# A change to a kernel

A Trainium2 kernel in Tile for eight cores. Each change is traced through the code before it is run; then its result is given, and at the end why.

## The inputs

From the reference program:

~~~python
kernel_name = 'mk_cond_seq_d2_seqx_r4_20015c'
~~~

The reference program's inputs, by name, type and shape, before any split over the cores:

~~~text
x: bfloat16 [8, 512, 288]
cond_1152: bfloat16 [8, 288]
L0_cond_P: bfloat16 [288, 64]
L0_cond_W: bfloat16 [2016, 288]
L0_cond_b: bfloat16 [2016]
L1_cond_w_adaln: bfloat16 [288, 1728]
L1_cond_b_adaln: bfloat16 [1728]
L1_cond_w_qkv: bfloat16 [288, 864]
L1_cond_b_qkv: bfloat16 [864]
L1_cond_w_proj: bfloat16 [288, 288]
L1_cond_b_proj: bfloat16 [288]
L1_cond_w_gate: bfloat16 [288, 4]
L1_cond_w1: bfloat16 [4, 288, 1152]
L1_cond_b1: bfloat16 [4, 1152]
L1_cond_w2: bfloat16 [4, 1152, 288]
L1_cond_b2: bfloat16 [4, 288]
~~~

## The kernel

This version passes the check below. Parts that the changes do not touch are left out, as marked.

~~~python
import numpy as np
from concourse import mybir
import concourse.bass as bass
F = mybir.dt.float32
BF = mybir.dt.bfloat16
H = mybir.dt.float16
I32 = mybir.dt.int32
A = mybir.AluOpType
AF = mybir.ActivationFunctionType
AX = mybir.AxisListType
PSUM = bass.MemoryType.PSUM
C8 = ("core_a", "core_b", "hbm")
NEWTON = 5
PRE = 3
N16 = 7
N32 = 2
SQ = 6
SHIFT = 40.0
SWEEP = 1.6
def input_shard_spec():
    return {"x": (C8, None, None), "L0_cond_W": (C8, None), "L0_cond_b": (C8,)}
def _consts():
    import ml_dtypes
    u = np.triu(np.ones((64, 64)), 1)
    e = np.eye(64)
    c = np.concatenate([e, -u - 0.5 * e, -3.0 * e, u, -0.5 * u, e / 24.0], axis=1).astype(np.float32)
    i = np.arange(64)
    idx = i * (127 - i) // 2 - i
    return np.eye(128).astype(ml_dtypes.bfloat16), c, idx.astype(np.int32).reshape(64, 1)
def kernel(tc, ins, outs):
    nc = tc.nc
    V, S, T, G, SY = nc.vector, nc.scalar, nc.tensor, nc.gpsimd, nc.sync
    inp_, cnp, idxnp = _consts()
    ident_dram = nc.inline_tensor(inp_, name="kident")
    cdram = nc.inline_tensor(cnp, name="kconsts")
    idram = nc.inline_tensor(idxnp, name="kidx")
    mm = T.matmul
    x_in, cond_in = ins["x"], ins["cond_1152"]
    vdram = nc.dram_tensor("vflat", [8, 252], F, kind="Internal")
    with tc.tile_pool(name="res", bufs=1) as res, tc.tile_pool(name="wk", bufs=2) as wk:
        fr_pool = tc.tile_pool(name="fr", bufs=1)
        fr = fr_pool.__enter__()
        cond_sb = fr.tile([8, 288], BF, name="cond_sb")
        S.dma_start(out=cond_sb[:], in_=cond_in[:, :])
        identb = res.tile([128, 128], BF, name="identb")
        SY.dma_start(out=identb[:], in_=ident_dram[:, :])
        W_sb = fr.tile([126, 2, 288], BF, name="W_sb")
        S.dma_start(out=W_sb[:], in_=ins["L0_cond_W"][:, :].rearrange("(t p) c -> p t c", p=126))
        P_sb = res.tile([96, 3, 64], BF, name="P_sb")
        SY.dma_start(out=P_sb[:], in_=ins["L0_cond_P"][:, :].rearrange("(c p) d -> p c d", p=96))
        cst = res.tile([64, 384], F, name="cst")
        SY.dma_start(out=cst[:], in_=cdram[:, :])
        bL0 = fr.tile([1, 252], BF, name="bL0")
        SY.dma_start(out=bL0[:], in_=ins["L0_cond_b"][:].rearrange("(o f) -> o f", o=1))
        idx = res.tile([64, 1], I32, name="idx")
        SY.dma_start(out=idx[:], in_=idram[:, :])
# ... lines 57 to 69 stand in the diff
        V.memset(bk_r[:], 0.0)
        V.memset(bk_r[:, :, 18:19], 1.0)
        V.memset(bq_r[:, :, 18:19], -SHIFT * 18.0 ** 0.5)
        bqkv = ins["L1_cond_b_qkv"]
        SY.dma_start(out=bq_r[:, :, 0:18], in_=bqkv[0:288].rearrange("(g j d) -> g j d", g=4, j=4))
# ... lines 75 to 84 stand in the diff
        SY.dma_start(out=wgr[:], in_=ins["L1_cond_w_gate"][256:288, :])
        b1_r = fr.tile([36, 128], BF, name="b1_r")
        SY.dma_start(out=b1_r[:], in_=ins["L1_cond_b1"][:, :].rearrange("e (m p) -> (e m) p", p=128))
        b2_sb = res.tile([4, 288], BF, name="b2_sb")
        SY.dma_start(out=b2_sb[:], in_=ins["L1_cond_b2"][:, :])
        w1_sb = res.tile([128, 2, 4, 1152], BF, name="w1_sb")
        w1r = res.tile([96, 4, 1152], BF, name="w1r")
        w2_sb = res.tile([128, 36, 288], BF, name="w2_sb")
        idf = cst[0:64, 0:64]
        cmask = cst[0:64, 64:128]
        idm3 = cst[0:64, 128:192]
        mU = cst[0:64, 192:256]
        mL = cst[0:64, 256:320]
        id24 = cst[0:64, 320:384]
        nhalf = res.tile([128, 4], F, name="nhalf")
        V.memset(nhalf[:], -0.5)
        ones1 = res.tile([1, 128], BF, name="ones1")
        V.memset(ones1[:], 1.0)
        twos1 = fr.tile([1, 8], BF, name="twos1")
        V.memset(twos1[:], 2.0)
        identh = res.tile([128, 128], H, name="identh")
        V.tensor_copy(identh[:], identb[:])
        wqk = res.tile([128, 3, 2, 16, 32], BF, name="wqk")
        va = res.tile([128, 4, 16, 20], H, name="va")
        x_rot = res.tile([128, 4, 288], F, name="x_rot")
        hT = res.tile([128, 3, 512], H, name="hT")
        G.memset(hT[96:128, :, :], 0.0)
        q_sb = res.tile([128, 4, 512], H, name="q_sb")
        k_sb = res.tile([128, 4, 512], H, name="k_sb")
        on = res.tile([128, 4, 288], H, name="on")
        x1 = res.tile([128, 4, 288], F, name="x1")
        modc = res.tile([128, 12], F, name="modc")
        b1c = res.tile([128, 36], F, name="b1c")
        zcol = res.tile([96, 1], F, name="zcol")
        V.memset(zcol[:], 0.0)
# ... lines 120 to 127 stand in the diff
        ones_f = res.tile([128, 1], F, name="ones_f")
        V.memset(ones_f[:], 1.0)
        hd = 18.0 ** -0.5
        ET = mybir.EngineType
        R = {}
        def mod_columns(psp, tag, stage, **kw):
            mc = psp.tile([128, 6], F, name="mc_ps", tag=tag, **kw)
            for vi in range(2):
# ... lines 136 to 153 stand in the diff
            else:
                V.tensor_copy(modc[:, 6:8], mc[:, 0:2])
                V.tensor_copy(modc[0:96, 8:9], mc[0:96, 2:3])
# ... lines 157 to 167 stand in the diff
            rs = pool.tile([128, 4], F, name="rs", bufs=1)
            nb = pool.tile([128, 4], F, name="nb", bufs=1)
            xh = pool.tile([128, 4, 288], H, name="xh", bufs=1)
            for b in range(2):
                for c in (2 * b, 2 * b + 1):
                    V.bn_stats(out=st[:, c, :], in_=x_rot[:, c, :])
                    V.bn_aggr(out=mv[:, c, :], in_=st[:, c, :])
                V.tensor_scalar(out=rs[:, 2 * b:2 * b + 2], in0=mv[:, 2 * b:2 * b + 2, 1], scalar1=1e-6, scalar2=None, op0=A.add)
                G.tensor_tensor(out=rs[:, 2 * b:2 * b + 2], in0=rs[:, 2 * b:2 * b + 2], in1=nhalf[:, 0:2], op=A.pow)
            for b in range(2):
                c0, c1 = 2 * b, 2 * b + 1
                V.scalar_tensor_tensor(out=nb[:, c1:c1 + 1], in0=mv[:, c1, 0:1], scalar=-1.0, in1=rs[:, c1:c1 + 1],
                                       op0=A.mult, op1=A.mult)
                V.tensor_scalar(out=xh[:, c0, :], in0=x_rot[:, c0, :], scalar1=mv[:, c0, 0:1], scalar2=rs[:, c0:c0 + 1],
                                op0=A.subtract, op1=A.mult)
                S.activation(xh[:, c1, :], x_rot[:, c1, :], AF.Identity, scale=rs[:, c1:c1 + 1], bias=nb[:, c1:c1 + 1])
            if mods:
                mods(0)
            for b in range(2):
                tp = psp.tile([96, 3, 256], H, name=f"tp{b}", tag=tags[b])
                for c in range(2):
                    for k in range(3):
                        T.transpose(out=tp[:, k, 128 * c:128 * c + 128], in_=xh[:, 2 * b + c, 96 * k:96 * k + 96], identity=identh[:])
                for k in range(3):
                    dst = hT[0:96, k, 256 * b:256 * b + 256]
                    if b == 0:
                        S.activation(dst, tp[:, k, :], AF.Identity, scale=modc[0:96, 3 + k:4 + k], bias=modc[0:96, k:k + 1])
                    else:
                        V.tensor_scalar(out=dst, in0=tp[:, k, :], scalar1=modc[0:96, 3 + k:4 + k],
                                        scalar2=modc[0:96, k:k + 1], op0=A.mult, op1=A.add)
        with tc.tile_pool(name="p1", bufs=2) as p1, \
             tc.tile_pool(name="ps1", bufs=1, space=PSUM) as ps1:
            def stt(out, in0, sc_, in1, op1=A.add):
                V.scalar_tensor_tensor(out=out, in0=in0, scalar=sc_, in1=in1, op0=A.mult, op1=op1)
            plan = []
            seq = [0]
            def at(t, fn):
                plan.append((t, seq[0], fn))
                seq[0] += 1
            def silu2(rows, src_t, nm):
                th = p1.tile([rows, 288], F, name=nm + "th", bufs=1)
                S.activation(th[:], src_t[:], AF.Tanh, scale=0.5)
                o = p1.tile([rows, 288], H, name=nm + "o", bufs=1)
                V.scalar_tensor_tensor(out=o[:], in0=th[:], scalar=1.0, in1=src_t[:], op0=A.add, op1=A.mult)
                return o
            def v_a():
                R["sc"] = silu2(8, cond_sb, "sc")
            def v_b():
                wt_ps = ps1.tile([96, 3, 256], BF, name="wt_ps", tag="mi")
                for k in range(3):
                    for t in range(2):
                        T.transpose(out=wt_ps[:, k, 126 * t:126 * t + 126], in_=W_sb[:, t, 96 * k:96 * k + 96],
                                    identity=identb[0:126, 0:126])
                WT = p1.tile([96, 3, 252], BF, name="WT", bufs=1)
                S.copy(WT[:], wt_ps[:, :, 0:252])
# ... lines 223 to 225 left out
                scT = p1.tile([96, 3, 8], H, name="scT", bufs=1)
                V.tensor_copy(scT[:], sct_ps[:])
                R["WT"], R["scT"] = WT, scT
            def v_c():
                v_ps = ps1.tile([8, 252], F, name="v_ps", tag="mi")
                for k in range(3):
                    mm(v_ps[:], lhsT=R["scT"][:, k, :], rhs=R["WT"][:, k, :], start=(k == 0), stop=False)
                mm(v_ps[:], lhsT=twos1[0:1, :], rhs=bL0[:], start=False, stop=True)
                vs = res.tile([8, 252], F, name="vs")
                S.copy(vs[:], v_ps[:])
                R["vs"] = vs
            def v_d():
# ... lines 238 to 243 left out
                G.indirect_dma_start(out=Au[:, 1:64], out_offset=None,
                                     in_=vdram[:, :].rearrange("r (f o) -> (r f) o", o=1),
                                     in_offset=bass.IndirectOffsetOnAxis(ap=idx[:, 0:1], axis=0),
                                     bounds_check=2015 - 62)
                R["Au"] = Au
                for k in range(3):
                    G.tensor_copy(wqk[0:96, k, :, :, 0:18], wqkv[0:96, k, 0:576].rearrange("p (t h d) -> p t h d", t=2, h=16))
            def p_early():
                G.memset(wqk[:], 0.0)
            def p_late():
                G.memset(va[:], 1.0)
# ... lines 255 to 260 left out
            def n_gram():
# ... lines 262 to 266 left out
                V.tensor_tensor_reduce(out=junk[:], in0=g_ps[:], in1=idf, op0=A.mult, op1=A.add,
                                       scale=1.0, scalar=0.0, accum_out=dg[:])
# ... lines 269 to 271 left out
                G.tensor_tensor(out=dsc[:], in0=dg[:], in1=nhalf[0:64, 0:1], op=A.pow)
                R["G"], R["dsc"] = G_sb, dsc
            def n_pt():
# ... lines 275 to 278 left out
                S.copy(PT[:], pt_ps[:])
                R["PTh"] = p1.tile([64, 64], H, name="PTh", bufs=1)
                G.tensor_copy(R["PTh"][:], PT[:, 0:64])
                R["PT"] = PT
            def n_init():
# ... lines 284 to 287 left out
                mm(gd_ps[:], lhsT=R["G"][:], rhs=X[:], start=True, stop=True)
# ... lines 289 to 301 left out
            def n_h2(half=False):
                def f():
# ... lines 304 to 310 left out
                    S.copy(Mn[:], m_ps[:])
                    if half:
                        R["Xh"] = p1.tile([64, 64], H, name="Xh", bufs=1)
                        R["Ch"] = p1.tile([64, 64], H, name="Ch", bufs=1)
                        S.copy(R["Xh"][:], x_ps[:])
                        V.tensor_copy(R["Ch"][:], Cn[:])
                    Xn = p1.tile([64, 64], F, name="Xn", tag="X", bufs=3)
                    S.copy(Xn[:], x_ps[:])
                    R["X"], R["C"], R["M"] = Xn, Cn, Mn
                return f
            def w_early_a():
# ... lines 322 to 324 left out
                S.copy(R["XTh"][:], xt_ps[:])
            def w_early_b():
# ... lines 327 to 330 left out
                S.copy(R["wah"][:], w_ps[:])
            def n_xt(nm):
                def f():
# ... lines 334 to 336 left out
                    S.copy(XT[:], xt_ps[:])
                    R[nm] = XT
                return f
            def n_w(nm, full):
                def f():
# ... lines 342 to 346 left out
                    S.copy(WWh[:], w_ps[:])
                    R[nm + "h"] = WWh
                    if full:
                        WW = p1.tile([64, 128], F, name="WW", bufs=1)
                        S.copy(WW[:], w_ps[:])
# ... lines 352 to 356 left out
            def x_t(k):
                def f():
# ... lines 359 to 363 left out
                    S.copy(R["xT"][:, k, :], xt[:])
# ... lines 365 to 376 left out
            def n_check():
                d_ = p1.tile([64, 64], F, name="mchk", bufs=1)
                G.tensor_tensor(out=d_[:], in0=R["M"][:], in1=idm3, op=A.subtract)
                G.tensor_tensor(out=d_[:], in0=d_[:], in1=idf, op=A.subtract)
                G.tensor_tensor(out=d_[:], in0=d_[:], in1=d_[:], op=A.mult)
# ... lines 382 to 400 left out
            def sweep(key, lowout, last=False, ahead=None):
                def f():
# ... lines 403 to 416 left out
                    V.tensor_tensor_reduce(out=jk[:], in0=src[:, 0:64], in1=idf, op0=A.mult, op1=A.add,
                                           scale=0.5, scalar=-0.5, accum_out=v_[:])
# ... lines 419 to 443 left out
            def e_a():
# ... lines 445 to 447 left out
                G.tensor_copy(w1_sb[0:1, 0, :, 0:1], Au[0:1, 1:5].rearrange("p (e o) -> p e o", o=1))
                G.tensor_copy(w1r[:, 0, 0:1], zcol[:])
                G.tensor_copy(w2_sb[0:1, 0:36:9, 0:1], Au[0:1, 1:5].rearrange("p (e o) -> p e o", o=1))
                for e in range(4):
                    SY.dma_start(out=w1_sb[:, :, e, :], in_=ins["L1_cond_w1"][e, 0:256].rearrange("(k p) n -> p k n", p=128))
                for r in range(3):
                    SY.dma_start(out=w1r[32 * r:32 * r + 32, :, :], in_=ins["L1_cond_w1"][:, 256:288, :].rearrange("e p n -> p e n"))
                for e in range(4):
                    SY.dma_start(out=w2_sb[:, 9 * e:9 * e + 9, :], in_=ins["L1_cond_w2"][e].rearrange("(m p) n -> p m n", p=128))
# ... lines 457 to 463 left out
            def e_b():
# ... lines 465 to 468 left out
                S.copy(B2[:], e_ps[:, 0:64])
                R["B2"] = B2
            def e_c():
# ... lines 472 to 476 left out
                S.copy(B34[:], e_ps[:])
# ... lines 478 to 481 left out
                B3 = B34[:, 0:64]
                B2q = p1.tile([64, 64], F, name="B2q", bufs=1)
                B2e = p1.tile([64, 64], F, name="B2e", bufs=1)
                B3o = p1.tile([64, 64], F, name="B3o", bufs=1)
                S.activation(B2q[:], B2[:], AF.Copy, scale=1.0 / 720)
                S.activation(B2e[:], B2[:], AF.Copy, scale=0.5)
                S.activation(B3o[:], B3, AF.Copy, scale=1.0 / 6)
                G.tensor_tensor(out=q1[:], in0=B2q[:], in1=id24, op=A.add)
                G.tensor_tensor(out=e0[:], in0=B2e[:], in1=idf, op=A.add)
                G.tensor_tensor(out=o0[:], in0=B3o[:], in1=B[:], op=A.add)
                G.tensor_tensor(out=LL[:, 0:64], in0=e0[:], in1=o0[:], op=A.add)
                G.tensor_tensor(out=LL[:, 64:128], in0=e0[:], in1=o0[:], op=A.subtract)
                R["B34"], R["q1"], R["LL"] = B34, q1, LL
            def e_d1():
                B, B34, q1 = R["B"], R["B34"], R["q1"]
                B3, B4 = B34[:, 0:64], B34[:, 64:128]
                qe = p1.tile([64, 64], F, name="qe", bufs=1)
                qo = p1.tile([64, 64], F, name="qo", bufs=1)
                QQ = p1.tile([64, 128], F, name="QQ", bufs=1)
                stt(qo[:], B3, 120.0 / 5040, B[:])
                stt(qe[:], B4, 1.0 / 40320, q1[:])
                stt(QQ[:, 0:64], qo[:], 1.0 / 120, qe[:])
                stt(QQ[:, 64:128], qo[:], -1.0 / 120, qe[:])
                R["QQ"] = QQ
            def e_d2():
                e_ps = ps1.tile([64, 128], F, name="e_ps2", tag="ex")
                mm(e_ps[:], lhsT=R["B34"][:, 64:128], rhs=R["QQ"][:], start=True, stop=True)
                RR = p1.tile([64, 128], F, name="RR", tag="RR")
                V.tensor_tensor(out=RR[:], in0=e_ps[:], in1=R["LL"][:], op=A.add)
                R["RR"] = RR
            def e_q(last):
                def f():
                    RR = R["RR"]
                    e_ps = ps1.tile([64, 128], F, name="e_ps3", tag="ex")
                    if not last:
                        mm(e_ps[:, 0:64], lhsT=RR[:, 64:128], rhs=RR[:, 0:64], start=True, stop=True)
                    mm(e_ps[:, 64:128], lhsT=RR[:, 0:64], rhs=RR[:, 64:128], start=True, stop=True)
                    if last:
                        FT = res.tile([64, 64], F, name="FT")
                        V.tensor_tensor(out=FT[:], in0=e_ps[:, 64:128], in1=idf, op=A.subtract)
                        R["FT"] = FT
                    else:
                        RRn = p1.tile([64, 128], F, name="RRn", tag="RR")
                        S.copy(RRn[:], e_ps[:])
                        R["RR"] = RRn
                return f
            at(22.96, e_a)
            at(24.25, e_b)
            at(24.4, e_c)
            at(25.95, e_d1)
            at(27.52, e_d2)
            te = 29.12
            for q in range(SQ):
# ... lines 535 to 544 stand in the diff
                T.transpose(out=bc_ps[:, 0:4], in_=bq_r[:].rearrange("g j d -> g (j d)"), identity=identb[0:4, 0:4])
                T.transpose(out=bc_ps[:, 4:8], in_=bk_r[:].rearrange("g j d -> g (j d)"), identity=identb[0:4, 0:4])
                S.activation(bcol[:, 0:4], bc_ps[:, 0:4], AF.Copy, scale=hd)
                S.copy(bcol[:, 4:8], bc_ps[:, 4:8])
            def a_b1():
                b1_ps = ps1.tile([128, 36], BF, name="b1_ps", tag="mi2")
                T.transpose(out=b1_ps[:], in_=b1_r[:], identity=identb[0:36, 0:36])
                S.copy(b1c[:], b1_ps[:])
            def a_bv():
# ... lines 554 to 561 stand in the diff
            def a_g(v6, gt, k):
                def f():
# ... lines 564 to 579 stand in the diff
            at(29.2, a_bv)
            def x_y(k):
                def f():
                    if k == 0:
                        R["yps"] = ps1.tile([64, 512], F, name="y_ps", tag="ch")
                    mm(R["yps"][:], lhsT=P_sb[:, k, :], rhs=R["xT"][:, k, :], start=(k == 0), stop=(k == 2))
                    if k == 2:
                        R["Y0"] = res.tile([64, 512], H, name="Y0")
                        S.copy(R["Y0"][:], R["yps"][:])
                return f
            def x_z():
                X5b = p1.tile([64, 64], H, name="X5b", bufs=1)
                S.copy(X5b[:], R["wb"][:])
                z_ps = ps1.tile([64, 512], F, name="z_ps", tag="mi2")
                mm(z_ps[:], lhsT=X5b[:], rhs=R["Y0"][:], start=True, stop=True)
                zT = p1.tile([64, 512], H, name="zT", bufs=1)
                S.copy(zT[:], z_ps[:])
                R["zT"] = zT
            def x_u(hh):
                def f():
                    if hh == 0:
                        R["UT"] = p1.tile([64, 288], H, name="UT", bufs=1)
                    ut_ps = ps1.tile([64, 144], F, name="ut_ps", tag="ch2")
                    mm(ut_ps[:], lhsT=R["wb"][:], rhs=R["PT"][:, 144 * hh:144 * hh + 144], start=True, stop=True)
                    S.copy(R["UT"][:, 144 * hh:144 * hh + 144], ut_ps[:])
                return f
            for k in range(3):
                at((27.54, 30.76, 33.96)[k], x_y(k))
            at(37.2, x_z)
            at(25.96, x_u(0))
            at(27.6, x_u(1))
            def x_pre(c):
                def f():
                    r_ps = ps1.tile([128, 288], F, name="r_ps", tag=("ch", "ch2", "mi", "mi2")[c])
                    mm(r_ps[:], lhsT=identb[:], rhs=x_sb[:, c, :], start=True, stop=False)
                    R.setdefault("rps", []).append(r_ps)
                return f
            def x_rotate():
                for c in range(1, 4):
                    x_pre(c)()
                sg0 = p1.tile([64, 1], F, name="sg0", bufs=1)
                sg = p1.tile([64, 1], F, name="sg", bufs=1)
                V.tensor_scalar(out=sg0[:], in0=state["v"][:], scalar1=-0.5, scalar2=-2.0, op0=A.is_ge, op1=A.mult)
                FTs = p1.tile([64, 64], H, name="FTs", bufs=1)
                stt(FTs[:], R["FT"][:], sg0[:, 0:1], R["FT"][:])
                V.tensor_scalar(out=sg[:], in0=sg0[:], scalar1=1.0, scalar2=None, op0=A.add)
                fv_ps = ps1.tile([64, 288], F, name="fv_ps", tag="sw")
                mm(fv_ps[:], lhsT=FTs[:], rhs=R["UT"][:], start=True, stop=True)
                FV = p1.tile([64, 288], H, name="FV", bufs=1)
                V.tensor_scalar(out=FV[:], in0=fv_ps[:], scalar1=sg[:, 0:1], scalar2=None, op0=A.mult)
                for c in range(4):
                    mm(R["rps"][c][:], lhsT=R["zT"][:, 128 * c:128 * c + 128], rhs=FV[:], start=False, stop=True)
                    S.copy(x_rot[:, c, :], R["rps"][c][:])
                layernorm1(p1, ps1, ("xp", "ex"), mods)
                n_check2()
                dv = p1.tile([64, 2], F, name="dv", bufs=1)
                V.tensor_tensor(out=dv[:, 0:1], in0=state["v"][:], in1=state["vp"][:], op=A.subtract)
                V.tensor_scalar(out=dv[:, 1:2], in0=state["v"][:], scalar1=0.5, scalar2=None, op0=A.add)
                V.tensor_tensor(out=dv[:], in0=dv[:], in1=dv[:], op=A.mult)
                V.tensor_scalar(out=dv[:, 0:1], in0=dv[:, 0:1], scalar1=9.0, scalar2=1e-13, op0=A.mult, op1=A.add)
# ... lines 640 to 646 stand in the diff
            with tc.manual_schedule(engines={ET.PE, ET.Activation, ET.DVE, ET.Pool}):
                for _, _, fn in sorted(plan, key=lambda p: (p[0], p[1])):
                    fn()
        def exact_rotation(pf, psf):
            big = 1e15
            Wm = pf.tile([64, 128], F, name="Wm")
            Uf = pf.tile([64, 64], F, name="Uf")
            Lf = pf.tile([64, 64], F, name="Lf")
            tm = pf.tile([64, 64], F, name="tm")
            vf = pf.tile([64, 1], F, name="vf")
            hf = pf.tile([64, 1], F, name="hf")
            rf = pf.tile([64, 1], F, name="rf")
            def clamp(out, in_):
                V.tensor_scalar(out=out, in0=in_, scalar1=big, scalar2=-big, op0=A.min, op1=A.max)
            def sweeps(shift):
                V.memset(Uf[:], 0.0)
                V.memset(Lf[:], 0.0)
                with tc.For_i(0, 66, 1):
                    s_ps = psf.tile([64, 128], F, name="sf")
                    mm(s_ps[:], lhsT=idf, rhs=Wm[:], start=True, stop=False)
                    mm(s_ps[:, 0:64], lhsT=Lf[:], rhs=Uf[:], start=False, stop=False)
                    mm(s_ps[:, 64:128], lhsT=Uf[:], rhs=Lf[:], start=False, stop=True)
                    V.tensor_tensor_reduce(out=tm[:], in0=s_ps[:, 0:64], in1=idf, op0=A.mult, op1=A.add,
                                           scale=0.5, scalar=(-0.5 if shift else 0.0), accum_out=vf[:])
                    if shift:
                        V.tensor_scalar(out=hf[:], in0=vf[:], scalar1=-0.5, scalar2=vf[:, 0:1], op0=A.is_ge, op1=A.add)
                    else:
                        V.tensor_copy(hf[:], vf[:])
                    V.reciprocal(rf[:], hf[:])
                    clamp(rf[:], rf[:])
                    clamp(Uf[:], s_ps[:, 0:64])
                    V.tensor_tensor(out=Uf[:], in0=Uf[:], in1=mU, op=A.mult)
                    V.tensor_scalar(out=Lf[:], in0=s_ps[:, 64:128], scalar1=rf[:, 0:1], scalar2=None, op0=A.mult)
                    clamp(Lf[:], Lf[:])
                    V.tensor_tensor(out=Lf[:], in0=Lf[:], in1=mL, op=A.mult)
            V.tensor_copy(Wm[:, 0:64], R["G"][:])
            V.tensor_copy(Wm[:, 64:128], R["G"][:])
            sweeps(False)
            dsf = pf.tile([64, 1], F, name="dsf")
            V.tensor_scalar(out=dsf[:], in0=vf[:], scalar1=2.0, scalar2=None, op0=A.mult)
            G.tensor_tensor(out=dsf[:], in0=dsf[:], in1=nhalf[0:64, 0:1], op=A.pow)
            def product(lhsT, rhs, out):
                q_ps = psf.tile([64, 64], F, name="qf", bufs=2)
                mm(q_ps[:], lhsT=lhsT, rhs=rhs, start=True, stop=True)
                V.tensor_copy(out, q_ps[:])
            Y = pf.tile([64, 64], F, name="Yf")
            V.tensor_tensor(out=Y[:], in0=Lf[:], in1=idf, op=A.add)
            K, KT = Lf, pf.tile([64, 64], F, name="KT0")
            product(Lf[:], idf, KT[:])
            for n in range(5):
                K2 = pf.tile([64, 64], F, name=f"K{n}")
                KT2 = pf.tile([64, 64], F, name=f"KT{n + 1}")
                product(KT[:], K[:], K2[:])
# ... lines 700 to 713 left out
            V.tensor_scalar(out=sg[:], in0=vf[:], scalar1=-0.5, scalar2=-2.0, op0=A.is_ge, op1=A.mult)
            V.tensor_scalar(out=sg[:], in0=sg[:], scalar1=1.0, scalar2=None, op0=A.add)
            XTh = pf.tile([64, 64], H, name="XTh")
            V.tensor_copy(XTh[:], XT[:])
            z_ps = psf.tile([64, 512], F, name="zf")
            mm(z_ps[:], lhsT=XTh[:], rhs=R["Y0"][:], start=True, stop=True)
            zT = pf.tile([64, 512], H, name="zTf")
            V.tensor_copy(zT[:], z_ps[:])
            u_ps = psf.tile([64, 288], F, name="uf")
            mm(u_ps[:], lhsT=XT[:], rhs=R["PT"][:], start=True, stop=True)
            UT = pf.tile([64, 288], H, name="UTf")
            V.tensor_copy(UT[:], u_ps[:])
            FTs = pf.tile([64, 64], H, name="FTsf")
            V.tensor_scalar(out=FTs[:], in0=R["FT"][:], scalar1=sg[:, 0:1], scalar2=None, op0=A.mult)
            fv_ps = psf.tile([64, 288], F, name="uf")
            mm(fv_ps[:], lhsT=FTs[:], rhs=UT[:], start=True, stop=True)
            FV = pf.tile([64, 288], H, name="FVf")
            V.tensor_scalar(out=FV[:], in0=fv_ps[:], scalar1=sg[:, 0:1], scalar2=None, op0=A.mult)
            for c in range(4):
                r_ps = psf.tile([128, 288], F, name="rf_", bufs=2)
                mm(r_ps[:], lhsT=zT[:, 128 * c:128 * c + 128], rhs=FV[:], start=True, stop=True)
                V.tensor_tensor(out=x_rot[:, c, :], in0=r_ps[:], in1=x_sb[:, c, :], op=A.add)
        PO = {"m": dict(offset=0), "n": dict(offset=14336)}
        def k_proj(g, hT, psp, tag, bufs, **kw):
            kp = psp.tile([128, 512], F, name="kp", tag=tag, bufs=bufs, **PO.get(tag, {}))
            for k in range(3):
                mm(kp[:], lhsT=wqk[:, k, 1, 4 * g:4 * g + 4, :].rearrange("p j d -> p (j d)"), rhs=hT[:, k, :],
                   start=(k == 0), stop=(k == 2))
            V.tensor_scalar(out=k_sb[:, g, :], in0=kp[:], scalar1=bcol[:, 4 + g:5 + g], scalar2=None, op0=A.add)
        def q_proj(g, h, psp, tag, bufs, on_act=False):
            qp = psp.tile([128, 256], F, name="qp", tag=tag, bufs=bufs, **PO.get(tag, {}))
            for k in range(3):
                mm(qp[:], lhsT=wqk[:, k, 0, 4 * g:4 * g + 4, :].rearrange("p j d -> p (j d)"), rhs=hT[:, k, 256 * h:256 * h + 256],
                   start=(k == 0), stop=(k == 2))
            dst = q_sb[:, g, 256 * h:256 * h + 256]
            if on_act:
                S.activation(dst, qp[:], AF.Identity, scale=hd, bias=bcol[:, g:g + 1])
            else:
                V.tensor_scalar(out=dst, in0=qp[:], scalar1=hd, scalar2=bcol[:, g:g + 1], op0=A.mult, op1=A.add)
        def v_proj(c, psp, tag, bufs):
            vp = psp.tile([128, 288], F, name="vp", tag=tag, bufs=bufs, **PO.get(tag, {}))
            for k in range(3):
                mm(vp[:], lhsT=hT[:, k, 128 * c:128 * c + 128], rhs=wqkv[:, k, 576:864], start=(k == 0), stop=(k == 2))
            V.tensor_copy(va[:, c, :, 0:18], vp[:].rearrange("p (h d) -> p h d", h=16))
        def normalise(op_, h, g, pool):
            rc = pool.tile([128, 2, 4, 1], F, name="rc", bufs=2)
            V.reciprocal(rc[:], op_[:, :, :, 18:19])
            for qc in range(2):
                V.tensor_tensor(out=on[:, 2 * h + qc, 72 * g:72 * g + 72].rearrange("p (j d) -> p j d", j=4),
                                in0=op_[:, qc, :, 0:18], in1=rc[:, qc, :, :].to_broadcast([128, 4, 18]), op=A.mult)
        def pv_all(op_, ptile, h, g):
            for j in range(4):
                for qc in range(2):
# ... lines 767 to 784 stand in the diff
        rs2 = res.tile([128, 4], F, name="rs2")
        xh2 = res.tile([128, 4, 288], H, name="xh2")
        hA = [res.tile([128, 2, 256], H, name=f"hA{h}") for h in range(2)]
        hR = [res.tile([96, 256], H, name=f"hR{h}") for h in range(2)]
        lg = res.tile([128, 4, 8], F, name="lg")
        V.memset(lg[:], -1e30)
        cw = res.tile([128, 4, 4], F, name="cw")
        acc = res.tile([128, 4, 288], F, name="acc")
        ysend = [res.tile([128, 288], BF, name=f"ysend{c}") for c in range(4)]
        def ln2_a(h):
            b = 2 * h
            for c in (b, b + 1):
                V.bn_stats(out=st2[:, c, :], in_=x1[:, c, :])
                V.bn_aggr(out=mv2[:, c, :], in_=st2[:, c, :])
            V.tensor_scalar(out=rs2[:, b:b + 2], in0=mv2[:, b:b + 2, 1], scalar1=1e-6, scalar2=None, op0=A.add)
            G.tensor_tensor(out=rs2[:, b:b + 2], in0=rs2[:, b:b + 2], in1=nhalf[:, 0:2], op=A.pow)
            for c in (b, b + 1):
                V.tensor_scalar(out=xh2[:, c, :], in0=x1[:, c, :], scalar1=mv2[:, c, 0:1], scalar2=rs2[:, c:c + 1],
                                op0=A.subtract, op1=A.mult)
        def ln2_b(h, psp, tag, bufs):
            tp = psp.tile([128, 3, 256], H, name="tph", tag=tag, bufs=bufs, **PO.get(tag, {}))
            for c in range(2):
                for k in range(2):
                    T.transpose(out=tp[:, k, 128 * c:128 * c + 128], in_=xh2[:, 2 * h + c, 128 * k:128 * k + 128], identity=identh[:])
                for r in range(3):
                    T.transpose(out=tp[32 * r:32 * r + 32, 2, 128 * c:128 * c + 128], in_=xh2[:, 2 * h + c, 256:288], identity=identh[:])
            for k in range(2):
                V.tensor_scalar(out=hA[h][:, k, :], in0=tp[:, k, :], scalar1=modc[:, 9 + k:10 + k],
                                scalar2=modc[:, 6 + k:7 + k], op0=A.mult, op1=A.add)
            V.tensor_scalar(out=hR[h][:], in0=tp[0:96, 2, :], scalar1=modc[0:96, 11:12], scalar2=modc[0:96, 8:9],
                            op0=A.mult, op1=A.add)
        def gate_a1(h, psp, tag, bufs, pool):
            lg_ps = psp.tile([128, 2, 4], F, name="lg_ps", tag=tag, bufs=bufs, **PO.get(tag, {}))
            for c in range(2):
                for k in range(2):
                    mm(lg_ps[:, c, :], lhsT=hA[h][:, k, 128 * c:128 * c + 128], rhs=wgate[:, k, :], start=(k == 0), stop=False)
                mm(lg_ps[:, c, :], lhsT=hR[h][0:32, 128 * c:128 * c + 128], rhs=wgr[:], start=False, stop=True)
            b = 2 * h
            lgh = lg[:, b:b + 2, :]
            V.tensor_copy(lgh[:, :, 0:4], lg_ps[:])
            mx = pool.tile([128, 2, 8], F, name="mx", bufs=1)
            for c in range(2):
                V.max(out=mx[:, c, :], in_=lgh[:, c, :])
            df = pool.tile([128, 2, 1], F, name="df", bufs=1)
            V.tensor_tensor(out=df[:], in0=mx[:, :, 0:1], in1=mx[:, :, 1:2], op=A.subtract)
            gst[h] = (lgh, mx, df)
        gst = {}
        def gate_a2(h, pool):
            lgh, mx, df = gst[h]
            b = 2 * h
            th = pool.tile([128, 2, 1], F, name="th", bufs=1)
            S.activation(th[:], df[:], AF.Tanh, scale=0.5)
            bc4 = [128, 2, 4]
            m1 = pool.tile(bc4, F, name="m1", bufs=1)
# ... lines 839 to 841 left out
            V.tensor_tensor(out=m1[:], in0=lgh[:, :, 0:4], in1=mx[:, :, 0:1].to_broadcast(bc4), op=A.is_ge)
            V.tensor_tensor(out=m2[:], in0=lgh[:, :, 0:4], in1=mx[:, :, 1:2].to_broadcast(bc4), op=A.is_ge)
# ... lines 844 to 846 left out
            V.tensor_tensor(out=m1[:], in0=m1[:], in1=g1[:].to_broadcast(bc4), op=A.mult)
            V.tensor_tensor(out=m2[:], in0=m2[:], in1=g2[:].to_broadcast(bc4), op=A.mult)
# ... lines 849 to 852 left out
        def gate_b(h, psp, tag, bufs, pool):
            cwb = gst[h]
            ct_ps = psp.tile([4, 256], BF, name="ct_ps", tag=tag, bufs=bufs, **PO.get(tag, {}))
# ... lines 856 to 860 left out
        def gate_c(h, c, cwT, psp, tag, bufs):
            bp = psp.tile([128, 288], F, name="bp", tag=tag, bufs=bufs, **PO.get(tag, {}))
# ... lines 863 to 868 left out
        def moe(h, psp, units, hooks={}):
            def w1(e, t):
                hps = [psp.tile([128, 512], F, name="hp_", bufs=5, offset=4096)[:, 0:256] for _ in range(3)]
# ... lines 872 to 882 left out
            def w2(e, c):
                cc_ = 2 * h + c
                ep = psp.tile([128, 512], F, name="ep", bufs=2, offset=0)[:, 0:288]
# ... lines 886 to 908 left out
        with tc.manual_schedule(engines={ET.PE, ET.Activation, ET.DVE, ET.Pool}):
            pts = {}
            def s_group(h, g, kp):
                pair = [ps3.tile([128, 2, 2, 256], F, name="sT", bufs=3, offset=4096) for _ in range(2)]
                for kk in range(2):
                    kc = 2 * kp + kk
                    for j in range(4):
                        mm(pair[j // 2][:, j % 2, kk, :], lhsT=k_sb[32 * j:32 * j + 19, g, 128 * kc:128 * kc + 128],
# ... lines 917 to 959 left out
        def flags_a(pool):
# ... lines 961 to 965 left out
            V.tensor_tensor_reduce(out=lo_t[:], in0=lo_t[:], in1=hi_t[:], op0=A.mult, op1=A.add,
                                   scale=1.0, scalar=0.0, accum_out=oka[:, 0:1])
        def flags_b(psp, tag, bufs):
            fl_ps = psp.tile([128, 1], F, name="fl_ps", tag=tag, bufs=bufs, **PO.get(tag, {}))
            mm(fl_ps[:], lhsT=oka[:, 0:1].to_broadcast([128, 128]), rhs=ones_f[:], start=True, stop=False)
            mm(fl_ps[:], lhsT=okq[:, 0:1].to_broadcast([64, 128]), rhs=ones_f[0:64, :], start=False, stop=False)
            mm(fl_ps[:], lhsT=okq[:, 1:2].to_broadcast([64, 128]), rhs=ones_f[0:64, :], start=False, stop=True)
            V.tensor_scalar(out=fmine[:], in0=fl_ps[:].to_broadcast([128, 4]), scalar1=8192.0 + 128.0, scalar2=None, op0=A.not_equal)
# ... lines 974 to 982 left out
        def send(cs, evs, ysend):
            with tc.collective(replica_groups=[list(range(8))], shared_outs=[evs[c][:] for c in cs], sems=len(cs)) as cc:
                for i, c in enumerate(cs):
                    cc.remote_dma_broadcast_einops(evs[c][:], ysend[c][:], remote_sem=cc.sems[i], repeat="R p f -> S p R f")
                for i, c in enumerate(cs):
                    cc.wait_inc(cc.sems[i], 16, acquire=[evs[c][:]])
                    SY.dma_start(out=outs[0][:, 128 * c:128 * c + 128, :].rearrange("r p n -> p r n"), in_=evs[c][:])
# ... lines 990 to 1017 left out
        with tc.If(bad > 0):
            with tc.tile_pool(name="pf", bufs=1) as pf:
                with tc.tile_pool(name="psf", bufs=1, space=PSUM) as psf:
                    exact_rotation(pf, psf)
                with tc.tile_pool(name="psg", bufs=1, space=PSUM) as psg:
                    layernorm1(pf, psg, ("qk", "qk"))
                    mt = pf.tile([128, 4, 128], H, name="mt")
                    G.memset(mt[:], 0.0)
# ... lines 1026 to 1079 left out
~~~

## The check

Each version is built for the chip and then run in the instruction-level simulator with its race detector on. The run must end, and the outputs must be finite and agree with the reference within bounds. A version can fail by a data race, a semaphore race, a deadlock, NaN or inf, wrong values, a read of memory that it has not written, or a refusal by the build. The simulator fills memory that was never written with NaN and refuses most reads of bytes that still belong to an earlier tile. Tile gives a tile its slot at its first write; tiles of one tag take their slots in the order in which the code first writes them, while other ready work may be reordered; a deadlock over slots is found when the kernel is built.

## Change 1, to the kernel above

~~~diff
--- before.py
+++ after.py
@@ -57,13 +57,12 @@
         x_sb = res.tile([128, 4, 288], BF, name="x_sb")
         SY.dma_start(out=x_sb[:], in_=x_in[0].rearrange("(c p) n -> p c n", p=128))
         pid = S.partition_id()
-        wada = fr.tile([96, 3, 1728], BF, name="wada")
-        SY.dma_start(out=wada[:], in_=ins["L1_cond_w_adaln"][:, :].rearrange("(k p) n -> p k n", p=96))
+        wada = fr.tile([97, 3, 1728], BF, name="wada")
+        SY.dma_start(out=wada[0:96, :, :], in_=ins["L1_cond_w_adaln"][:, :].rearrange("(k p) n -> p k n", p=96))
         wqkv = res.tile([128, 3, 864], BF, name="wqkv")
         G.memset(wqkv[96:128, :, :], 0.0)
         SY.dma_start(out=wqkv[0:96, :, :], in_=ins["L1_cond_w_qkv"][:, :].rearrange("(k p) n -> p k n", p=96))
-        bada_1 = fr.tile([1, 1728], BF, name="bada_1")
-        SY.dma_start(out=bada_1[:], in_=ins["L1_cond_b_adaln"][:].rearrange("(o f) -> o f", o=1))
+        SY.dma_start(out=wada[96:97, 0, :], in_=ins["L1_cond_b_adaln"][:].rearrange("(o f) -> o f", o=1))
         bq_r = fr.tile([4, 4, 32], BF, name="bq_r")
         bk_r = fr.tile([4, 4, 32], BF, name="bk_r")
         V.memset(bq_r[:], 0.0)
@@ -75,10 +74,9 @@
         SY.dma_start(out=bk_r[:, :, 0:18], in_=bqkv[288:576].rearrange("(g j d) -> g j d", g=4, j=4))
         bv_1 = fr.tile([1, 288], BF, name="bv_1")
         SY.dma_start(out=bv_1[:], in_=bqkv[576:864].rearrange("(o f) -> o f", o=1))
-        bp_1 = fr.tile([1, 288], BF, name="bp_1")
-        SY.dma_start(out=bp_1[:], in_=ins["L1_cond_b_proj"][:].rearrange("(o f) -> o f", o=1))
-        wproj = fr.tile([96, 3, 288], BF, name="wproj")
-        SY.dma_start(out=wproj[:], in_=ins["L1_cond_w_proj"][:, :].rearrange("(k p) n -> p k n", p=96))
+        wproj = fr.tile([97, 3, 288], BF, name="wproj")
+        SY.dma_start(out=wproj[96:97, 0, :], in_=ins["L1_cond_b_proj"][:].rearrange("(o f) -> o f", o=1))
+        SY.dma_start(out=wproj[0:96, :, :], in_=ins["L1_cond_w_proj"][:, :].rearrange("(k p) n -> p k n", p=96))
         wgate = res.tile([128, 2, 4], BF, name="wgate")
         SY.dma_start(out=wgate[:], in_=ins["L1_cond_w_gate"][0:256, :].rearrange("(k p) n -> p k n", p=128))
         wgr = res.tile([32, 4], BF, name="wgr")
@@ -120,8 +118,8 @@
         gmsa = res.tile([128, 288], F, name="gmsa")
         gmlp = res.tile([128, 288], F, name="gmlp")
         bcol = res.tile([128, 8], F, name="bcol")
-        wpg = res.tile([96, 3, 288], H, name="wpg")
-        bpg = res.tile([1, 288], H, name="bpg")
+        wpg = res.tile([128, 3, 288], H, name="wpg")
+        G.memset(wpg[96:128, :, :], 0.0)
         okq = res.tile([64, 4], F, name="okq")
         oka = res.tile([128, 2], F, name="oka")
         dens = res.tile([128, 4, 4, 4], F, name="dens")
@@ -136,18 +134,17 @@
                 v6 = (0, 1, 3, 4)[2 * stage + vi]
                 for m in range(3):
                     ci = 3 * vi + m
-                    if stage == 0:
-                        parts = [(0, 96, 288 * v6 + 96 * m)]
-                    elif m < 2:
-                        parts = [(0, 128, 288 * v6 + 128 * m)]
-                    else:
-                        parts = [(32 * r, 32, 288 * v6 + 256) for r in range(3)]
-                    for p0, n, col in parts:
-                        for k in range(3):
-                            mm(mc[p0:p0 + n, ci:ci + 1], lhsT=wada[:, k, col:col + n], rhs=R["sO"][:, k:k + 1],
-                               start=(k == 0), stop=False)
-                        mm(mc[p0:p0 + n, ci:ci + 1], lhsT=bada_1[0:1, col:col + n], rhs=ones1[0:1, 0:1],
-                           start=False, stop=True)
+                    w = 96 if stage == 0 else 128
+                    col = 288 * v6 + w * m
+                    for k in range(3):
+                        kk = 97 if k == 0 else 96
+                        if stage == 0 or m < 2:
+                            mm(mc[0:w, ci:ci + 1], lhsT=wada[0:kk, k, col:col + w], rhs=R["sO"][0:kk, k:k + 1],
+                               start=(k == 0), stop=(k == 2))
+                        else:
+                            for r in range(3):
+                                mm(mc[32 * r:32 * r + 32, ci:ci + 1], lhsT=wada[0:kk, k, col:col + 32],
+                                   rhs=R["sO"][0:kk, k:k + 1], start=(k == 0), stop=(k == 2))
             if stage == 0:
                 S.copy(modc[0:96, 0:3], mc[0:96, 0:3])
                 S.activation(modc[0:96, 3:6], mc[0:96, 3:6], AF.Identity, bias=ones_f[0:96, 0:1])
@@ -157,11 +154,11 @@
                 V.tensor_scalar(out=modc[:, 9:11], in0=mc[:, 3:5], scalar1=1.0, scalar2=None, op0=A.add)
                 V.tensor_scalar(out=modc[0:96, 11:12], in0=mc[0:96, 5:6], scalar1=1.0, scalar2=None, op0=A.add)
         def proj_bias(psp, tag, **kw):
-            bw_ps = psp.tile([1, 288], F, name="bw_ps", tag=tag, **kw)
+            bw_ps = psp.tile([128, 288], F, name="bw_ps", tag=tag, **kw)[96:97, :]
             for k in range(3):
-                mm(bw_ps[:], lhsT=R["bvT"][:, k:k + 1], rhs=wproj[:, k, :], start=(k == 0), stop=False)
-            mm(bw_ps[:], lhsT=ones1[0:1, 0:1], rhs=bp_1[:], start=False, stop=True)
-            V.tensor_tensor(out=bpg[:], in0=bw_ps[:], in1=gmsa[0:1, :], op=A.mult)
+                kk = 97 if k == 0 else 96
+                mm(bw_ps, lhsT=R["bvT"][0:kk, k:k + 1], rhs=wproj[0:kk, k, :], start=(k == 0), stop=(k == 2))
+            V.tensor_tensor(out=wpg[96:97, 0, :], in0=bw_ps, in1=gmsa[96:97, :], op=A.mult)
         def layernorm1(pool, psp, tags, mods=None):
             st = pool.tile([128, 4, 6], F, name="st", bufs=1)
             mv = pool.tile([128, 4, 2], F, name="mv", bufs=1)
@@ -535,10 +532,11 @@
                 at(te, e_q(q == SQ - 1))
                 te += SWEEP
             def a_so():
-                sO = res.tile([96, 3], H, name="sO")
-                S.activation(sO[:].unsqueeze(2), R["scT"][:, :, bass.ds(pid, 1)], AF.Copy, scale=0.5)
-                sOb = p1.tile([96, 3, 128], H, name="sOb", bufs=1)
-                S.copy(sOb[:], sO[:].unsqueeze(2).to_broadcast([96, 3, 128]))
+                sO = res.tile([97, 3], H, name="sO")
+                G.memset(sO[96:97, :], 1.0)
+                S.activation(sO[0:96, :].unsqueeze(2), R["scT"][:, :, bass.ds(pid, 1)], AF.Copy, scale=0.5)
+                sOb = p1.tile([97, 3, 128], H, name="sOb", bufs=1)
+                S.copy(sOb[:], sO[:].unsqueeze(2).to_broadcast([97, 3, 128]))
                 R["sO"], R["sOb"] = sO, sOb
             def a_bt():
                 bc_ps = ps1.tile([128, 8], BF, name="bc_ps", tag="mi2")
@@ -554,8 +552,9 @@
                 bv_ps = ps1.tile([96, 4], F, name="bv_ps", tag="mi2")
                 for k in range(3):
                     mm(bv_ps[:, k:k + 1], lhsT=bv_1[0:1, 96 * k:96 * k + 96], rhs=ones1[0:1, 0:1], start=True, stop=True)
-                bvT = res.tile([96, 3], H, name="bvT")
-                S.copy(bvT[:], bv_ps[:, 0:3])
+                bvT = res.tile([97, 3], H, name="bvT")
+                G.memset(bvT[96:97, :], 1.0)
+                S.copy(bvT[0:96, :], bv_ps[:, 0:3])
                 R["bvT"] = bvT
             def mods(stage):
                 mod_columns(ps1, "mc", 0)
@@ -564,16 +563,15 @@
                     if k == 0:
                         R["gp"] = ps1.tile([128, 288], F, name="gp", tag="mc")
                     gp = R["gp"]
-                    if k < 3:
-                        mm(gp[:], lhsT=R["sOb"][:, k, :], rhs=wada[:, k, 288 * v6:288 * v6 + 288], start=(k == 0), stop=False)
-                    else:
-                        mm(gp[:], lhsT=ones1[0:1, :], rhs=bada_1[0:1, 288 * v6:288 * v6 + 288], start=False, stop=True)
+                    kk = 97 if k == 0 else 96
+                    mm(gp[:], lhsT=R["sOb"][0:kk, k, :], rhs=wada[0:kk, k, 288 * v6:288 * v6 + 288], start=(k == 0), stop=(k == 2))
+                    if k == 2:
                         S.copy(gt[:], gp[:])
                 return f
             at(14.9, a_so)
             tg = 0.0
             for v6, gt, ts_ in ((2, gmsa, (17.0, 18.9, 20.8, 21.5)), (5, gmlp, (24.45, 29.16, 32.36, 35.56))):
-                for k in range(4):
+                for k in range(3):
                     at(ts_[k], a_g(v6, gt, k))
             at(24.42, a_bt)
             at(25.99, a_b1)
@@ -640,7 +638,7 @@
                 V.tensor_tensor(out=okq[:, 1:2], in0=dv[:, 1:2], in1=dv[:, 0:1], op=A.is_gt)
             def a_wp():
                 for k in range(3):
-                    G.tensor_tensor(out=wpg[:, k, :], in0=wproj[:, k, :], in1=gmsa[0:96, :], op=A.mult)
+                    G.tensor_tensor(out=wpg[0:96, k, :], in0=wproj[0:96, k, :], in1=gmsa[0:96, :], op=A.mult)
             at(37.3, x_pre(0))
             at(max(t_s, te) + 0.2, x_rotate)
             at(37.0, a_wp)
@@ -767,18 +765,19 @@
                     for kc in range(4):
                         mm(op_[:, qc, j, 0:19], lhsT=ptile(kc, j, qc), rhs=va[:, kc, 4 * g + j, 0:19],
                            start=(kc == 0), stop=(kc == 3))
-        oT = res.tile([96, 3, 256], H, name="oT")
+        oT = res.tile([128, 3, 256], H, name="oT")
+        G.memset(oT[96:128, :, :], 0.0)
+        G.memset(oT[96:97, 0, :], 1.0)
         def proj_a(h, psp, tag, bufs):
             tp = psp.tile([96, 3, 256], H, name="tpo", tag=tag, bufs=bufs, **PO.get(tag, {}))
             for c in range(2):
                 for k in range(3):
                     T.transpose(out=tp[:, k, 128 * c:128 * c + 128], in_=on[:, 2 * h + c, 96 * k:96 * k + 96], identity=identh[:])
-            V.tensor_copy(oT[:], tp[:])
+            V.tensor_copy(oT[0:96, :, :], tp[:])
         def proj_b(h, c, psp, tag, bufs):
             pp = psp.tile([128, 288], F, name="pp", tag=tag, bufs=bufs, **PO.get(tag, {}))
             for k in range(3):
-                mm(pp[:], lhsT=oT[:, k, 128 * c:128 * c + 128], rhs=wpg[:, k, :], start=(k == 0), stop=False)
-            mm(pp[:], lhsT=ones1[0:1, :], rhs=bpg[:], start=False, stop=True)
+                mm(pp[:], lhsT=oT[:, k, 128 * c:128 * c + 128], rhs=wpg[:, k, :], start=(k == 0), stop=(k == 2))
             V.tensor_tensor(out=x1[:, 2 * h + c, :], in0=pp[:], in1=x_rot[:, 2 * h + c, :], op=A.add)
         st2 = res.tile([128, 4, 6], F, name="st2")
         mv2 = res.tile([128, 4, 2], F, name="mv2")
~~~

### Trace

1. The hunks in order.
 - Hunk 1: `wada` grows from 96 to 97 partitions. The adaln bias lands in `wada[96:97, 0, :]`, and `bada_1` goes.
 - Hunk 2: `wproj` grows to 97 partitions, with the projection bias in row 96, k=0. `bp_1` goes.
 - Hunk 3: `wpg` becomes 128 partitions with rows 96-127 zeroed. `bpg` goes.
 - Hunk 4: `mod_columns` folds the bias into k=0 with K=97. The m=2 case of stage 1 now has k outside and r inside.
 - Hunk 5: `proj_bias` writes PSUM partition 96 and then `wpg[96:97, 0, :]`.
 - Hunk 6: `sO` and `sOb` get a row of ones.
 - Hunk 7: `bvT` gets a row of ones.
 - Hunk 8: `a_g` runs three steps instead of four.
 - Hunk 9: `a_wp` writes rows 0:96.
 - Hunk 10: `oT` becomes 128 partitions with a constant row, and `proj_b` drops its bias matmul.

2. `wada`. Rows 0:96 come from one DMA for all k, and row 96 from another for k=0 only. So `wada[96, 1, :]` and `wada[96, 2, :]` stay unwritten and hold NaN. Does any matmul read them? In `mod_columns`, `kk = 97 if k == 0 else 96`: k=0 reads rows 0:97 of plane 0, while k=1 and k=2 read rows 0:96. `a_g` has the same expression. The NaN rows are never operands.

3. `sO`. `G.memset(sO[96:97, :], 1.0)` fills row 96 in all three columns, and the activation fills rows 0:96 from `R["scT"][:, :, bass.ds(pid, 1)]`, whose shape [96,3,1] matches `sO[0:96, :].unsqueeze(2)`. `S.copy(sOb[:], ...)` reads 97 rows, all written. The bias row thus meets exactly 1.0, while the 0.5 scale touches only rows 0:96. For k=0 the product is the 96-row sum plus 1.0 times the bias, as before. The fp16 stationary beside a bf16 moving operand is the pairing the weights already had.

4. Stage 0 indices: w=96 and col = 288*v6 + 96*m, so m=0,1,2 give +0, +96, +192, the old columns. Stage 1: w=128, giving +0, +128, +256. The m=2 slice takes `col:col + 32`, which ends at +288, inside the v6 block. For v6=4 that is 1152+288=1440, below 1728. The reads by `modc` are rows 0:96 for columns 2 and 5, and r=0..2 writes exactly 0:96.

5. Does the new order at m=2 break accumulation? At k=0, r=0,1,2 each start into `mc[32*r:32*r+32, ci]`, then k=1 and then k=2 with stop. Three groups are open together in one bank. The Trainium skill's PSUM page says one start clears the bank only on the 32-partition quadrants it writes, and that groups in different quadrants are independent. Partitions 0-31, 32-63 and 64-95 are three quadrants, so r=1's start leaves r=0's bits set. Earlier columns lose their bits but are already finished, and only bits are cleared, not data. All three use the whole row span (K=97 or 96), so no two different row tiles write one bank. The partial sums survive.

6. `wproj`. Row 96 is written for k=0 only. `proj_bias` reads `wproj[0:kk, k, :]` with kk=97 only at k=0. `bvT` has row 96 all ones and rows 0:96 from `bv_ps[:, 0:3]`. The result is the sum of bv times wproj, plus b_proj. `a_wp` now reads `wproj[:, k, :]` as in0 beside an output `wpg[0:96, k, :]`. Is in0 97 partitions against 96? The line must be read as printed: `G.tensor_tensor(out=wpg[0:96, k, :], in0=wproj[:, k, :], in1=gmsa[0:96, :], op=A.mult)`. Hunk 2 declares `wproj = fr.tile([97, 3, 288], BF, name="wproj")`, so `wproj[:, k, :]` is [97, 288], while out and in1 are [96, 288]. The old tile was 96 partitions, so the colon was right then. The hunk edits this line but leaves in0 unsliced.

7. Following that further: for k=0 the element counts per partition agree (288), but the partition counts are 97, 96 and 96. An elementwise instruction carries one active-channel count; the Trainium skill's SBUF page says "the instruction carries a single `num_active_channels` count". Three operands that disagree in dim 0 have no encoding as written. A builder that compares operand shapes stops here while tracing. If the count were taken from the output, rows 0:96 would be computed and nothing would go wrong at k=0. If a simulator applied whole operands, shapes [97,288] and [96,288] would not combine; at k=1 row 96 of `wproj` is moreover unwritten. Each of these but the output-count reading ends in failure, and the earliest is the build. `a_wp` is scheduled unconditionally by `at(37.0, a_wp)`, so the line is met on every trace.

8. Remaining places. `bw_ps` is a [128, 288] tile sliced at partition 96: output column tile 96 with M=1, a start the TensorE page allows. `wpg[96:97, 0, :]`, `bw_ps` and `gmsa[96:97, :]` all start at partition 96, with only one PSUM input. `gmsa` is filled on 128 rows by `S.copy(gt[:], gp[:])`.

9. `oT` and `wpg` at K=128. Rows 97-127 are zero on both sides. Row 96 is 1.0 times the bias at k=0, and 0 times 0 at k=1 and k=2. `proj_a` copies only `oT[0:96, :, :]`, so the constant row survives both halves. Tile orders the two Pool memsets and the later VectorE write of `wpg` by overlap.

10. `a_g` runs k=0,1,2, stop falls on k=2 and the copy follows it. The two gates share tag `mc`: the first ends at 20.8 and the second begins at 24.45, so no slot cycle arises. The added Pool memsets wait for nothing later in the plan. Space shrinks, since `bada_1`, `bp_1` and `bpg` are gone and partition growth costs no bytes per partition.

11. Weighing: the bias folding itself is arithmetically sound, and the unwritten rows 96 at k=1,2 are avoided by every matmul. The one fault is `in0=wproj[:, k, :]`, 97 partitions against 96 for output and in1, met on every schedule while the kernel is built. The forecast is a refusal by the build; a NaN or unwritten read would come second, only if mismatched operands were accepted.

Verdict before the run: the build refuses it (chance of passing: 6 in 100).

### Result

The version passed the check.

## Why change 1 passed

A near version was refused by the build:

~~~text
AssertionError: matmul: the stationary operand (lhsT) lowers to [[5184, 97], [0, 3], [1, 32]], which must be a [K, M] pattern with exactly one free dimension (got 3 dims including the partition dim); slice or rearrange lhsT so its free dims merge (the compiler back end: "RHS AP can only have one free dimension")
~~~

From that version to this one:

~~~diff
--- before.py
+++ after.py
@@ -143,6 +143,7 @@
                                start=(k == 0), stop=(k == 2))
                         else:
-                            mm(mc[0:96, ci:ci + 1], lhsT=wada[0:kk, k, col:col + 32].unsqueeze(1).to_broadcast([kk, 3, 32]),
-                               rhs=R["sO"][0:kk, k:k + 1], start=(k == 0), stop=(k == 2))
+                            for r in range(3):
+                                mm(mc[32 * r:32 * r + 32, ci:ci + 1], lhsT=wada[0:kk, k, col:col + 32],
+                                   rhs=R["sO"][0:kk, k:k + 1], start=(k == 0), stop=(k == 2))
             if stage == 0:
                 S.copy(modc[0:96, 0:3], mc[0:96, 0:3])
~~~

The riskiest rewrite is the third column of stage 1 in `mod_columns`, where one 32-column weight slice must fill partitions 0-95.

The near version did this with one matmul and a broadcast `lhsT`. The build refused its pattern `[[5184, 97], [0, 3], [1, 32]]`: 5184 is 3 × 1728, 97 is `kk` at k=0, and the step-0 dimension of 3 cannot merge with the 32 columns. The rule, one free dimension for the stationary operand, comes from the message.

Here `for r in range(3):` passes the plain slice `lhsT=wada[0:kk, k, col:col + 32]` and repeats it over output partitions.

With k outside and r inside, three accumulation groups stand open in one bank. The Trainium skill's PSUM page says a start clears bits only in the quadrants its output touches. `mc[32 * r:32 * r + 32, ci:ci + 1]` gives each group its own quadrant, so no partial sum is lost.

Row 96 of `wada` is written only for k=0, and `kk = 97 if k == 0 else 96` keeps the unwritten planes out of every matmul.

`a_wp` leaves the new row of `wproj` out as well: its added line reads `in0=wproj[0:96, k, :]`, so output and both inputs span 96 partitions.

On a chip. No chip run of this version is shown, and a pass in the simulator leaves that open.

The trace in hindsight. Steps 6, 7 and 11 went wrong on one misreading. They quote `in0=wproj[:, k, :]` as the new line of `a_wp`, but that is the input of the line the diff removes; the added line has `in0=wproj[0:96, k, :]`. Step 6's claim that the hunk leaves in0 unsliced is therefore false, the mismatch of 97 against 96 partitions that step 7 reasons about is not in this version, and the refusal that step 11 forecasts has no ground. The run says nothing about operands whose partition counts differ.

Step 3 is also loose: fp16 `sOb` is stationary in `a_g`, but in `mod_columns` the bf16 `wada` is stationary and fp16 `sO` moves.

Steps 4 and 5 reached the right lines and closed columns and quadrants, yet never checked the shape of `lhsT`, the point on which the near version failed.

To carry over. When a bias row is folded into a weight tile, check that each stationary slice keeps a single free dimension, that groups left open together in one bank, each with its own start, write different quadrants, and that the unwritten planes of the new row stay outside every matmul. Before a line of a diff is called a fault, read its added form and not the removed one.
